# A change to a kernel

A Trainium2 kernel in raw Bass. Each change is traced through the code before it is run; then its result is given, and at the end why.

## The inputs

From the reference program:

~~~python
kernel_name = 'mk_flamingo_gated_d1_seqx_r4_d9c9ec'
~~~

The reference program's inputs, by name, type and shape:

~~~text
x: float32 [4, 512, 512]
ctx_1024: float32 [4, 512, 256]
g_xattn: float32 [1]
g_ffn: float32 [1]
L0_xattn_Wq: float32 [128, 256]
L0_xattn_bq: float32 [128]
L0_xattn_Wk: float32 [128, 256]
L0_xattn_bk: float32 [128]
L0_ffn_Wr: float32 [64, 512]
L0_ffn_router_bias: float32 [64]
L0_ffn_affinity: float32 [64, 4]
L0_ffn_te_W1: float32 [256, 512]
L0_ffn_te_b1: float32 [256]
L0_ffn_te_W2: float32 [4, 256]
L0_ffn_te_b2: float32 [4]
L0_ffn_Wg: float32 [64, 512, 128]
L0_ffn_Wu: float32 [64, 512, 128]
L0_ffn_Wd: float32 [64, 128, 512]
L0_ffn_Sg: float32 [2, 512, 512]
L0_ffn_Su: float32 [2, 512, 512]
L0_ffn_Sd: float32 [2, 512, 512]
~~~

## The kernel

This version passes the check below. Parts that the changes do not touch are left out, as marked.

~~~python
import numpy as np
import concourse.bass as bass
from concourse import mybir
from contextlib import ExitStack
B, T, D, C, DK = 4, 512, 512, 256, 128
E, F, KTOP, ND, NSH = 64, 128, 4, 4, 2
NT = B * T // 128
GMIN, GMAX = 16, 24
RANKS = B * T
RESULTS = KTOP * B * T
PAR = {}
def _layout():
    at = 0
    for name, w in (("wq", 256), ("wk", 256), ("bqk", 2), ("g", 2), ("ident", 128), ("rb", 64), ("wr", 256),
                    ("te1", 1024), ("tb1", 2), ("te2", 8), ("tb2", 4), ("aff", 256), ("iota", 64),
                    ("eoff", 64), ("half", 128), ("tri", 128), ("one", 128),
                    ("spill", 128), ("tile", 3), ("sum2", 64), ("sum4", 1), ("quad", 1)):
        PAR[name] = (at, at + w)
        at += w
    return at
PARW = _layout()
PAR0, PAR1 = PAR["wk"][1], PAR["ident"][1]
EVERY = 1
UNITS = [(0, 0, 3, 1), (1, 0, 3, 1), (1, 1, 2, 1), (3, 1, 2, 1)]
DISPATCH = (4, 12, 3)
PER_BATCH = 24
NYG = 5
STATIC_UNITS, TAIL_UNITS = 31, 16
RT, RP, CH, DW, TD = 20, 4, 22, 15, 9
LN_ORDER = [(1, 0), (1, 1), (2, 0), (1, 2), (2, 1), (1, 3), (2, 2), (2, 3)]
LN_STEPS = [5 if kind == 1 else 4 for kind, b in LN_ORDER]
class Sems:
    def __init__(self, nc, ctx):
        self.nc, self.ctx, self.all = nc, ctx, {}
    def __call__(self, name):
        if name not in self.all:
            self.all[name] = self.ctx.enter_context(self.nc.semaphore(name))
        return self.all[name]
class Chain:
    def __init__(self, e, sem, at=0):
        self.e, self.sem, self.n = e, sem, at
    def after(self, n=None):
        self.e.wait_ge(self.sem, self.n if n is None else n)
    def step(self, ins):
        ins.then_inc(self.sem, 1)
        self.n += 1
        return self.n
def shared_unit(u):
    b, r = divmod(u, PER_BATCH)
    if r < 16:
        return ("up" if r % 2 else "gate"), b, r // 2
    return ("rest" if r % 2 else "first"), b, (r - 16) // 2
def shared_group(kind, b, i):
    return 20 * b + (2 * i + (kind == "up") if kind in ("gate", "up") else 16 + i)
def first_part_banks():
    turn, done = [], [0]
    def take(name, b, n):
        turn.extend((name, b, i) for i in range(n))
    def unit(n):
        for u in range(done[0], done[0] + n):
            kind, b, i = shared_unit(u)
            if kind == "rest":
                assert len(turn) - turn.index(("first", b, i)) <= 8
            else:
                turn.append((kind, b, i))
        done[0] += n
    def qk(b):
        take("q", b, 1)
        take("k", b, 1)
    qk(0)
    qk(1)
    take("en", 0, 4)
    take("en", 1, 4)
    take("trA", 0, 4)
    take("skip", 1, 4)
    for b in range(B):
        if b:
            take("lg", b - 1, 1)
        take("xm", b, 4)
        if b + 2 < B:
            qk(b + 2)
        unit(UNITS[b][0])
        if b:
            take("pos", b - 1, 1)
        take("tr2", b, 4)
        if b + 2 < B:
            take("en", b + 2, 4)
        unit(UNITS[b][1])
        take("h1", b, 1)
        take("lgT", b, 1)
        unit(1)
        take("h2", b, 1)
        unit(UNITS[b][2] - 1)
        take("l2", b, 1)
        unit(UNITS[b][3])
    take("lg", B - 1, 1)
    unit(DISPATCH[0])
    take("pos", B - 1, 1)
    take("cnt", 0, 1)
    unit(DISPATCH[1])
    take("tab", 0, 1)
    unit(DISPATCH[2])
    return turn, {g: n for n, g in enumerate(turn)}
FIRST_UNITS = sum(sum(u) for u in UNITS) + sum(DISPATCH)
MIDDLE_UNITS = STATIC_UNITS + len(range(GMIN, GMAX + 1, EVERY))
assert FIRST_UNITS + MIDDLE_UNITS + TAIL_UNITS == PER_BATCH * B
def later_banks(place):
    order = [u for u in map(shared_unit, range(FIRST_UNITS, PER_BATCH * B)) if u[0] != "rest"]
    edge = order.index(shared_unit(FIRST_UNITS + MIDDLE_UNITS))
    where, last = {}, {}
    for n, g in enumerate(order):
        k = n % 2 if n < edge else (n - edge) % 8
        where[g] = (k, last.get(k), n >= edge)
        last[k] = g
    return where
def build(nc, x, xT_in, ctxT, par, wsh, wgu, wd, tok, out):
    fp32, i32 = mybir.dt.float32, mybir.dt.int32
    u32, bf16 = mybir.dt.uint32, mybir.dt.bfloat16
    ALU, ACT, AX = mybir.AluOpType, mybir.ActivationFunctionType, mybir.AxisListType
    ctx = ExitStack()
    with ctx:
        S = Sems(nc, ctx)
        def sb(name, shape, dt=fp32):
            return ctx.enter_context(nc.sbuf_tensor(name, shape, dt))
        P_ = sb("par_sb", [128, PARW])
        def p(name, a=0, b=None):
            lo, hi = PAR[name]
            return P_[:, lo + a:(hi if b is None else lo + b)]
        acc = sb("acc", [128, NT, D])
        xTm = sb("xTm", [128, B - 1, 4, T])
        hsm = sb("hsm", [128, 8, 512])
        shw = sb("shw", [128, NSH, 3, 4, 512])
        ar = sb("ar", [128, 17536])
        small = sb("small", [128, 96])
        info = sb("info", [128, 8], i32)
        rows_s = sb("rows_s", [128, 128], i32)
        rows_g = sb("rows_g", [128, 128], i32)
        tokid = sb("tokid", [128, KTOP, NT], i32)
        empty = rows_s
        rows_q = p("wq").bitcast(i32).rearrange("p (j n) -> p j n", j=4)
        def cut(t, a, shape):
            n = int(np.prod(shape))
            v = t[:, a:a + n]
            if len(shape) == 2:
                v = v.rearrange("p (a b) -> p a b", a=shape[0])
            return v
        xr = cut(ar, 0, [4, 512])
        cx = [cut(ar, 2048 + 1024 * i, [2, 512]) for i in range(2)]
        qks = [cut(ar, 4096, [2, 512]), cut(ar, 13312, [2, 512])]
        Am = [cut(ar, 5120 + 2048 * i, [4, 512]) for i in range(2)]
        AT = cut(ar, 9216, [4, 512])
        xn = [cut(ar, 11264 + 2048 * i, [4, 512]) for i in range(2)]
        lg, lb, ex, tmp = (cut(ar, 15360 + 256 * i, [4, E]) for i in range(4))
        Msum = ar[:, 16384:16896].bitcast(bf16).rearrange("p (a b) -> p a b", a=NT)
        Run = ar[:, 16896:17408].bitcast(bf16).rearrange("p (a b) -> p a b", a=NT)
        tri_one = ar[:, 17408:17536].bitcast(bf16)
        tri, one = tri_one[:, 0:128], tri_one[:, 128:256]
        lt = sb("lt", [128, 512])
        h1s = p("tri", 0, 256)
        xT = [xTm[:, b % 3, :, :] for b in range(B)]
        hs = [hsm[:, n, :] for n in range(8)]
        cnt = cut(ar, 15360, [6, E])
        cni = cnt[:, 4:6, :].bitcast(i32)
        two, tw2, over, rowt = (cut(ar, 15744 + 128 * i, [2, E]) for i in range(4))
        tc = cut(ar, 16256, [16, 2])
# ... lines 166 to 177 left out
        bank = [ctx.enter_context(nc.psum_tensor(f"bank{i}", [128, 512], fp32)) for i in range(8)]
        xnd = nc.dram_tensor("xnd", (NT * 128, D), fp32)
        tabd = nc.dram_tensor("tabd", (E * RANKS + 256, 1), i32)
        xnq = xnd.ap().rearrange("n (q d) -> (n q) d", q=4)
        yd = nc.dram_tensor("yd", (RESULTS + GMAX * 512, D), fp32)
# ... lines 183 to 208 left out
        def result_bank(t):
            return bank[(2, 3, 6, 7)[t % 4]]
        def whole(g):
            return 4 if g == 0 else 2 if g < GMIN else 3
        def nth_whole(g, i=0):
            return sum(map(whole, range(g))) + i
        def nth_spread(g, i=0):
            return 4 * g - nth_whole(g) + i - whole(g)
        def gathered(g, i):
            return sum(16 if i < whole(h) else 64 for h in range(g + 1))
        def bc(ap, shape):
            return ap.to_broadcast(shape)
        turn, place = first_part_banks()
        def bank_of(name, b, i=0):
            return bank[place[name, b, i] % 8]
        last_on = {n % 8: g for n, g in enumerate(turn)}
        later = later_banks(place)
        def shared_bank(kind, b, i):
            key = ("first" if kind == "rest" else kind, b, i)
            return bank_of(*key) if key in place else bank[later[key][0]]
        def ln_count(kind, b):
            return LN_ORDER.index((kind, b))
        def ln_end(n):
            return sum(LN_STEPS[:n + 1])
        def own_units(do):
            at = [0]
            def unit(n=1):
                for _ in range(n):
                    if at[0] < PER_BATCH * B:
                        do(*shared_unit(at[0]))
                        at[0] += 1
            return unit
        def group_units(g):
            return (g + 1) * STATIC_UNITS // GMIN - g * STATIC_UNITS // GMIN
        def end_units(j):
            return (j + 1) * TAIL_UNITS // NT - j * TAIL_UNITS // NT
        def tile_program(e, unit, work, last=None):
            for g in range(GMIN):
# ... lines 247 to 260 left out
        def sync_program(e):
            def load_x(b):
                e.dma_start(acc[:, 4 * b:4 * b + 4, :],
                            x[b].rearrange("(c p) d -> p c d", p=128)).then_inc(S(f"d_x{b}"), 16)
            def load_cx(b):
                if b >= 2:
                    e.wait_ge(S("qk"), 2 * (b - 2) + 2)
                for k in range(2):
                    e.dma_start(cx[b % 2][:, k, :], ctxT[b, :, k, :]).then_inc(S(f"d_cx{b % 2}{k}"), 16)
            def load_xr(b):
                if b:
                    e.wait_ge(S("xm"), 4 * b)
                e.dma_start(xr, xT_in[b]).then_inc(S("d_xr"), 16)
            def spread_A(b):
                z = b % 2
                e.wait_ge(S("at"), 2 * b + 2)
                e.wait_ge(S("ata"), 2 * b + 2)
                if b == 1:
                    e.wait_ge(S("trA"), 4)
                else:
                    e.wait_ge(S(f"d_sa{b - 1}"), 256)
                for q in range(4):
                    for j in range(4):
                        e.dma_start(Am[1 - z][32 * q:32 * q + 32, :, 128 * j:128 * j + 128],
                                    Am[z][32 * j:32 * j + 32, :, 128 * q:128 * q + 128]).then_inc(S(f"d_sa{b}"), 16)
# ... lines 286 to 314 left out
            def experts(t):
                reason = "the dispatch takes the minimum with the last expert"
                def pair(a, high):
                    return nc.values_load_multi_w_load_instructions(
                        info[t:t + 1, a:a + 2], engines=[mybir.EngineType.SP], min_val=0, max_val=high,
                        skip_runtime_bounds_check_because=reason)[1]
                return zip(pair(0, E - 1), pair(2, 1))
            def load_up(t):
                m, z = t // 2 % 2, t % 2
                if t >= 4:
                    e.wait_ge(S("eG"), t - 3)
                for c, (w, load) in enumerate(experts(t)):
                    e.dma_start(wup[4 * m + 2 * z + c], wgu[bass.ds(w, 1), :, :].rearrange("o p n -> (o p) n"),
                                cond=load).then_inc(S(f"d_wu{2 * m + z}"), 16)
            def load_down(t):
                m, z = t // 2 % 2, t % 2
                if t >= 4:
                    e.wait_ge(S("eY"), t - 3)
                for c, (w, load) in enumerate(experts(t)):
                    e.dma_start(wdn[4 * m + 2 * z + c], wd[bass.ds(w, 1), :, :].rearrange("o p n -> (o p) n"),
                                cond=load).then_inc(S(f"d_wd{2 * m + z}"), 16)
            e.wait_ge(S("xm"), 16)
            e.wait_ge(S("info"), 1)
            def work(g):
                for t in range(4 * g, 4 * g + 4):
                    load_up(t)
                if g == 1:
                    e.wait_ge(S("sh"), 36)
                if g:
                    last(g)
            def last(g):
                for t in range(4 * g - 4, 4 * g):
                    load_down(t)
            tile_program(e, lambda n=1: None, work, last)
            def load_results(j):
                if j >= NYG:
                    e.wait_ge(S("comb"), 4 * (j - NYG + 1))
                e.dma_start(yg[j % NYG], yd.ap()[512 * j:512 * j + 512, :].rearrange("(p k) d -> p k d", k=KTOP)
                            ).then_inc(S(f"d_yg{j % NYG}"), 16)
# ... lines 354 to 363 left out
        def pool_program(e):
# ... lines 365 to 367 left out
            def norm(kind, b):
                n = ln_count(kind, b)
                h = (n + 1) % 2
                m, s, r, nb = mv[:, h], rs[:, h, 0, :], rs[:, h, 1, :], rs[:, h, 2, :]
                e.wait_ge(S("ag"), 4 * n + 4)
                sd.step(e.tensor_scalar(s, m[:, :, 1], 1e-5, None, ALU.add))
                if n == 0:
                    e.wait_ge(S("mh"), 1)
                sd.after()
                sd.step(e.tensor_tensor(r, s, mhalf[:, :], ALU.pow))
                sd.after()
                if kind == 1:
                    q = slice(4 * b, 4 * b + 4)
                    if b == 0:
                        e.wait_ge(S("tanh"), 1)
                    sd.step(e.tensor_scalar(s1[:, q], r, tg1, None, ALU.mult))
                    sd.after()
                    sd.step(e.tensor_tensor(nb, m[:, :, 0], s1[:, q], ALU.mult))
                    sd.after()
                    sd.step(e.tensor_scalar(c1[:, q], nb, -1.0, None, ALU.mult))
                else:
                    sd.step(e.tensor_tensor(nb, m[:, :, 0], r, ALU.mult))
                    sd.after()
                    sd.step(e.tensor_scalar(nb, nb, -1.0, None, ALU.mult))
                assert sd.n == ln_end(n)
            def running(b):
                e.wait_ge(S("rt"), RT * (b + 1))
                for c in range(4):
                    j = 4 * b + c
                    if j == 0:
                        rp.step(e.memset(Run[:, 0, :], 0.0))
                    else:
                        rp.after()
                        rp.step(e.tensor_tensor(Run[:, j, :], Run[:, j - 1, :], Msum[:, j - 1, :], ALU.add))
            def scatter(b, first, last):
                if b == 0 and first == 0:
                    e.wait_ge(S("d_tab0"), 32)
                    e.wait_ge(S("d_tok"), 16)
                for k in range(first, last):
                    e.wait_ge(S("addr"), 4 * b + k + 1)
                    for c in range(4):
                        j = 4 * b + c
                        e.indirect_dma_start(tabd.ap()[:, :],
                                             bass.IndirectOffsetOnAxis(ap=sloti[:, k, j:j + 1], axis=0),
                                             tokid[:, k, j:j + 1], None).then_inc(S(f"d_sc{b}"), 16)
            def gather(t):
                g, i = divmod(t, 4)
                if g and i < whole(g - 1):
                    e.wait_ge(S("eT"), nth_whole(g - 1, i) + 1)
                elif g:
                    e.wait_ge(S("eV"), nth_spread(g - 1, i) + 1)
                if i < whole(g):
# ... lines 420 to 428 left out
            def store(t):
                e.wait_ge(S("eE"), t + 1)
                e.indirect_dma_start(yd.ap()[:, :], bass.IndirectOffsetOnAxis(ap=rows_s[:, t:t + 1], axis=0),
                                     ysb[t % 4], None).then_inc(S(f"d_y{t % 4}"), 16)
# ... lines 433 to 459 left out
            def gathers(g):
                for t in range(4 * g, 4 * g + 4):
                    gather(t)
            def stores(g):
                for t in range(4 * g, 4 * g + 4):
                    store(t)
            def work(g):
                if g + 1 < GMIN:
                    gathers(g + 1)
                elif g + 1 < GMAX:
                    n = e.value_load(info[0:1, 4:5], min_val=GMIN, max_val=GMAX)
                    with e.If(n > g + 1):
                        gathers(g + 1)
                if g:
                    stores(g - 1)
            def last(g):
                stores(g - 1)
                for t in range(4 * g - 4, 4 * g):
                    e.wait_ge(S(f"d_y{t % 4}"), 16 * g)
            tile_program(e, lambda n=1: None, work, last)
            e.nop().then_inc(S("yall"), 1)
        def scalar_program(e):
# ... lines 482 to 484 left out
            e.activation(small[:, 0:2], p("g"), ACT.Tanh).then_inc(S("tanh"), 1)
            def qk(b):
                e.wait_ge(S("qk"), 2 * b + 1)
                qs, ks = qks[b == 1][:, 0, :], qks[b == 1][:, 1, :]
                if b >= 2:
                    e.wait_ge(S("en"), 4 if b == 2 else 4 * b)
                e.activation(qs, bank_of("q", b)[:, :], ACT.Identity, bias=p("bqk", 0, 1)).then_inc(S("qs"), 1)
                e.wait_ge(S("qk"), 2 * b + 2)
                e.activation(ks, bank_of("k", b)[:, :], ACT.Identity, bias=p("bqk", 1, 2)).then_inc(S("ks"), 1)
            def energy(b):
                z = b % 2
                for m in range(4):
# ... lines 497 to 499 left out
                    if b:
                        e.wait_ge(S("ri"), 4 * (b - 1) + m + 1)
                    e.activation(Am[z][:, m, :], bank_of("en", b, m)[:, :], ACT.Exp, bias=nmx[:, m:m + 1],
                                 accum_out=sm[:, m:m + 1]).then_inc(S("exp"), 1)
                    if m % 2:
                        e.wait_ge(S("ri"), 4 * b + m + 1)
                        e.activation(Am[z][:, m, :], Am[z][:, m, :], ACT.Copy,
                                     scale=ri[:, m:m + 1]).then_inc(S("ata"), 1)
            def norm(kind, b):
                n = ln_count(kind, b)
                h = (n + 1) % 2
                r, nb = rs[:, h, 1, :], rs[:, h, 2, :]
                e.wait_ge(S("sd"), ln_end(n))
                if kind == 1:
                    for c in range(4):
                        a = acc[:, 4 * b + c, :]
                        e.activation(a, a, ACT.Identity,
                                     bias=c1[:, 4 * b + c:4 * b + c + 1]).then_inc(S("n1a"), 1)
                    return
                if b >= 2:
                    e.wait_ge(S("tr2"), 4 * (b - 2) + 4)
                    e.wait_ge(S(f"d_xn{b - 2}"), 16)
                e.wait_ge(S("x1"), 4 * b + 4)
                for c in range(2, 4):
                    e.activation(xn[b % 2][:, c, :], acc[:, 4 * b + c, :], ACT.Identity, bias=nb[:, c:c + 1],
                                 scale=r[:, c:c + 1]).then_inc(S("n2a"), 1)
            def turn_A(b):
                for n in range(4):
                    e.wait_ge(S("trA"), 4 * b + n + 1)
                    e.activation(AT[:, n, :], bank_of("trA", b, n)[:, :], ACT.Copy).then_inc(S("AT"), 1)
            def second_turn(b):
                for c in range(4):
                    e.wait_ge(S("tr2"), 4 * b + c + 1)
                    if c == 0 and b == B - 1:
                        e.wait_ge(S("sh"), 16)
                    e.activation(xT[b][:, :, 128 * c:128 * c + 128],
                                 bank_of("tr2", b, c)[:, :].rearrange("p (k t) -> p k t", k=4),
                                 ACT.Copy).then_inc(S("xT"), 1)
            def task_parts(b):
                e.wait_ge(S("h1"), b + 1)
                if b:
                    e.wait_ge(S("h2"), b)
                else:
                    e.wait_ge(S("tri"), 1)
                e.activation(h1s, bank_of("h1", b)[:, 0:256], ACT.Copy).then_inc(S("h1s"), 1)
            def logits(b):
                e.wait_ge(S("lgT"), b + 1)
                if b:
                    e.wait_ge(S("lg"), b)
                e.activation(lt[:, :], bank_of("lgT", b)[:, :], ACT.Copy).then_inc(S("lt"), 1)
            def task_hidden(b):
                e.wait_ge(S("h2"), b + 1)
                if b == 0:
                    e.wait_ge(S("d_par2"), 16)
                for j in range(2):
                    e.activation(small[:, 20 + 2 * b + j:21 + 2 * b + j], bank_of("h2", b)[:, j:j + 1], ACT.Gelu,
                                 bias=p("tb1", j, j + 1)).then_inc(S("gelu"), 1)
            def task_dist(b):
                e.wait_ge(S("td"), TD * b + 3)
                r = row[:, b, :]
                e.activation(r[:, 4:8], r[:, 0:4], ACT.Exp, bias=r[:, 9:10],
                             accum_out=r[:, 10:11]).then_inc(S("tde"), 1)
            def router(b):
                e.wait_ge(S("rt"), RT * b + 4)
                if b:
                    e.wait_ge(S("ch"), CH * b)
                e.activation(ex, tmp[:, :, :], ACT.Exp).then_inc(S("rexp"), 1)
            def shared(kind, b, i):
                if kind != "gate":
                    return
                g = shared_group(kind, b, i)
                e.wait_ge(S("sh"), g + 1)
                if b:
                    e.wait_ge(S("sh"), 20 * b)
                e.activation(hs[i], shared_bank(kind, b, i)[:, :], ACT.Silu).then_inc(S("silu"), 1)
            unit = own_units(shared)
            qk(0)
            qk(1)
            energy(0)
            turn_A(0)
            norm(1, 0)
            energy(1)
            norm(1, 1)
            for b in range(B):
                if b:
                    router(b - 1)
                norm(2, b)
                if b + 2 < B:
                    qk(b + 2)
                unit(UNITS[b][0])
                second_turn(b)
                if b + 2 < B:
                    assert UNITS[b][1] == 0
                    task_parts(b)
                    logits(b)
                    energy(b + 2)
                else:
                    unit(UNITS[b][1])
                    task_parts(b)
                    logits(b)
                unit(1)
                task_hidden(b)
                unit(UNITS[b][2] - 1)
                task_dist(b)
                if b + 2 < B:
                    norm(1, b + 2)
                unit(UNITS[b][3])
            router(3)
            unit(sum(DISPATCH))
            def turned(t):
                g, i = divmod(t, 4)
                e.wait_ge(S("eT"), nth_whole(g, i) + 1)
                if g:
                    e.wait_ge(S("eG"), t - 3)
                e.activation(xgT[i], bank[2 + i % 2][:, :].rearrange("p (k t) -> p k t", k=4),
                             ACT.Copy).then_inc(S("eX"), 1)
            def gated(t):
                e.wait_ge(S("eG"), t + 1)
                if t >= 2:
                    e.wait_ge(S("eH"), t - 1)
                e.activation(sg[t % 2], bank[4 + t % 2][:, 0:128], ACT.Silu).then_inc(S("eS"), 1)
            def work(g):
                for i in range(whole(g)):
                    turned(4 * g + i)
                for t in range(4 * g, 4 * g + 4):
                    gated(t)
            tile_program(e, unit, work)
            e.activation(small[:, 80:81], small[:, 0:1], ACT.Copy).then_inc(S("endA"), 1)
            for j in range(NT):
                unit(end_units(j))
        def vector_program(e):
            e.memset(empty[:, :], RESULTS).then_inc(S("zero"), 1)
            def norm(kind, b):
                n = ln_count(kind, b)
                h = (n + 1) % 2
                m, r = mv[:, h], rs[:, h, 1, :]
                if n >= 2:
                    k0, b0 = LN_ORDER[n - 2]
                    if k0 == 1:
                        e.wait_ge(S("sd"), ln_end(n - 2))
                    else:
                        e.wait_ge(S("n2a"), 2 * b0 + 2)
                        e.wait_ge(S("n2d"), 2 * b0 + 2)
                for c in range(4):
                    if kind == 1:
                        if c == 0:
                            e.wait_ge(S(f"d_x{b}"), 16)
                    else:
                        e.wait_ge(S("x1"), 4 * b + c + 1)
                    if n:
                        e.wait_ge(S("ag"), 4 * (n - 1) + c + 1)
                    e.bn_stats(stats[:, c, :], acc[:, 4 * b + c, :]).then_inc(S("bn"), 1)
                    e.wait_ge(S("bn"), 4 * n + c + 1)
                    e.bn_aggr(m[:, c, :], stats[:, c, :]).then_inc(S("ag"), 1)
                if kind == 2:
                    e.wait_ge(S("sd"), ln_end(n) - 2)
                    if b >= 2:
                        e.wait_ge(S("tr2"), 4 * (b - 2) + 4)
                        e.wait_ge(S(f"d_xn{b - 2}"), 16)
                    for c in range(2):
                        e.tensor_scalar(xn[b % 2][:, c, :], acc[:, 4 * b + c, :], m[:, c, 0:1], r[:, c:c + 1],
                                        ALU.subtract, ALU.mult).then_inc(S("n2d"), 1)
            def energy(b):
                z = b % 2
                def highest(m):
                    e.wait_ge(S("en"), 4 * b + m + 1)
                    if b:
                        e.wait_ge(S("nmx"), 4 * (b - 1) + m + 1)
                    e.reduce_max(mx[:, m:m + 1], bank_of("en", b, m)[:, :], AX.X).then_inc(S("mx"), 1)
                    e.wait_ge(S("mx"), 4 * b + m + 1)
                    if b:
                        e.wait_ge(S("exp"), 4 * (b - 1) + m + 1)
                    e.tensor_scalar(nmx[:, m:m + 1], mx[:, m:m + 1], -1.0, None, ALU.mult).then_inc(S("nmx"), 1)
                highest(0)
                for m in range(4):
                    if m < 3:
                        highest(m + 1)
                    e.wait_ge(S("exp"), 4 * b + m + 1)
                    if b:
                        if m % 2:
# ... lines 680 to 687 left out
            def turn_A(b):
                e.wait_ge(S(f"d_sa{b}"), 256)
                e.wait_ge(S("xm"), 4 * b)
                for m in range(4):
                    e.transpose(AT[:, :, 128 * m:128 * m + 128].rearrange("p k (j s) -> p k j s", j=4),
                                Am[1 - b % 2][:, m, :].rearrange("p (j k f) -> p k j f", j=4, k=4)
                                ).then_inc(S("AT"), 1)
            def mixed(b):
                for c in range(4):
                    a = acc[:, 4 * b + c, :]
                    e.wait_ge(S("xm"), 4 * b + c + 1)
                    e.wait_ge(S("n1a"), 4 * b + c + 1)
                    e.scalar_tensor_tensor(a, bank_of("xm", b, c)[:, :], s1[:, 4 * b + c:4 * b + c + 1], a, ALU.mult,
                                           ALU.add).then_inc(S("x1"), 1)
            def second_turn(b):
                xm = small[:, 4 + 4 * b:8 + 4 * b]
                for c in range(4):
                    e.wait_ge(S("xT"), 4 * b + c + 1)
                    if b and c == 0:
                        e.wait_ge(S("xms"), 6 * b)
                    e.tensor_reduce(xp[:, c, :], xT[b][:, :, 128 * c:128 * c + 128], AX.X, ALU.add).then_inc(S("xms"), 1)
                e.wait_ge(S("xms"), 6 * b + 4)
                e.tensor_reduce(xm, xp[:, :, :].rearrange("p c k -> p k c"), AX.X, ALU.add).then_inc(S("xms"), 1)
                e.wait_ge(S("xms"), 6 * b + 5)
                e.tensor_scalar(xm, xm, 1.0 / T, None, ALU.mult).then_inc(S("xms"), 1)
            td = Chain(e, S("td"))
            def task_dist(b):
# ... lines 715 to 728 left out
                for n in range(1, 4):
                    td.after()
                    td.step(e.scalar_tensor_tensor(d, aff[0:1, n, :], r[:, 12 + n:13 + n], d, ALU.mult, ALU.add))
            rt = Chain(e, S("rt"))
            ch = Chain(e, S("ch"))
            def router(b):
                pb = bank_of("lg", b)
                iota = bc(p("iota").unsqueeze(1), [128, 4, E])
                def index(k):
                    return bc(i8f[:, 4 * b:4 * b + 4, k:k + 1], [128, 4, E])
                e.wait_ge(S("lg"), b + 1)
                if b:
                    ch.after()
                rt.step(e.tensor_copy(lg[:, :, :], pb[:, 0:256].rearrange("p (c e) -> p c e", c=4)))
                rt.after()
                t0 = rt.step(e.tensor_tensor(lb[:, :, :], lg[:, :, :], bc(p("rb").unsqueeze(1), [128, 4, E]), ALU.add))
                rt.step(e.tensor_reduce(rmx[:, :], lg[:, :, :], AX.X, ALU.max))
                rt.after()
                if b:
                    e.wait_ge(S("rexp"), b)
                rt.step(e.tensor_tensor(tmp[:, :, :], lg[:, :, :], bc(rmx[:, :].unsqueeze(2), [128, 4, E]),
                                        ALU.subtract))
                for c in range(4):
                    rt.after(t0)
                    rt.step(e.max(v8[:, c, :], lb[:, c, :]))
                    rt.after()
                    rt.step(e.max_index(i8[:, c, :], v8[:, c, :], lb[:, c, :]))
                rt.after()
                rt.step(e.tensor_copy(i8f[:, 4 * b:4 * b + 4, :], i8[:, :, :]))
                M = Msum[:, 4 * b:4 * b + 4, :]
                for k in range(4):
                    rt.after()
                    rt.step(e.tensor_tensor(M if k == 0 else lg, iota, index(k), ALU.is_equal))
                    if k:
                        rt.after()
                        rt.step(e.tensor_tensor(M, M, lg, ALU.add))
                assert rt.n == RT * (b + 1)
            def ranked(b):
                e.wait_ge(S("pos"), b + 1)
                rt.after()
                ch.step(e.tensor_tensor(lb, bank_of("pos", b)[:, 0:256].rearrange("p (c e) -> p c e", c=4),
                                        bc(p("eoff").unsqueeze(1), [128, 4, E]), ALU.add))
            def chosen(b, first, last):
                if first == 0:
                    e.wait_ge(S("rexp"), b + 1)
                    ch.step(e.tensor_reduce(Zs[:, 4 * b:4 * b + 4], ex, AX.X, ALU.add))
                for k in range(first, last):
                    q = slice(4 * b, 4 * b + 4)
                    ch.after()
                    ch.step(e.tensor_tensor(lg, bc(p("iota").unsqueeze(1), [128, 4, E]),
                                            bc(i8f[:, 4 * b:4 * b + 4, k:k + 1], [128, 4, E]), ALU.is_equal))
                    ch.after()
                    ch.step(e.tensor_tensor(tmp, lg, lb, ALU.mult))
                    ch.after()
                    ch.step(e.tensor_reduce(slot[:, k, q], tmp, AX.X, ALU.add))
                    ch.after()
                    e.tensor_copy(sloti[:, k, q], slot[:, k, q]).then_inc(S("addr"), 1)
                    ch.step(e.tensor_tensor(tmp, lg, ex, ALU.mult))
                    ch.after()
                    ch.step(e.tensor_reduce(Es[:, k, q], tmp, AX.X, ALU.add))
                assert ch.n == CH * b + 2 + 5 * last
            def shared(kind, b, i):
                if kind == "up":
# ... lines 792 to 795 left out
                if kind == "rest":
# ... lines 797 to 799 left out
                    if b < 3:
                        e.wait_ge(S("x1"), 4 * b + i + 1)
                    elif i < 3:
                        e.wait_ge(S("comb"), 4 * done[0])
                    else:
# ... lines 805 to 810 left out
            def dispatch():
                def t(i):
                    return tc[:, i, :]
                def one_of(i, n=0):
                    return tc[:, i, n:n + 1]
                def wide(ap):
                    return bc(ap.unsqueeze(2), [128, 2, E])
                def along(ap):
                    return bc(ap.unsqueeze(1), [128, 2, E])
                m8, jt, j0 = (p("tile", i, i + 1) for i in range(3))
                ti = tc.bitcast(i32)
                pc = bank_of("cnt", 0)
                e.wait_ge(S("cnt"), 1)
                ch.after()
                dp.step(e.tensor_scalar(cni[:, 0, :], pc[:, 0:64], 63.0, None, ALU.add))
                dp.after()
                dp.step(e.tensor_scalar(cni[:, 1, :], cni[:, 0, :], 6, None, ALU.arith_shift_right))
                dp.after()
                dp.step(e.tensor_scalar(cnt[:, 0, :], cni[:, 1, :], 0.0, None, ALU.max))
                src, step = 0, 1
                while step < 64:
                    dst = 1 if src != 1 else 2
                    dp.after()
                    dp.step(e.tensor_copy(cnt[:, dst, 0:step], cnt[:, src, 0:step]))
                    dp.step(e.tensor_tensor(cnt[:, dst, step:64], cnt[:, src, step:64], cnt[:, src, 0:64 - step],
                                            ALU.add))
                    src, step = dst, 2 * step
                incl, halves = cnt[:, src, :], cnt[:, 0, :]
                unit(2)
                dp.after()
# ... lines 841 to 893 left out
            def weighting():
                dp.after()
                ch.after()
                dw.step(e.reciprocal(wz[:, 0, :], Zs[:, :]))
                for k in range(4):
# ... lines 899 to 921 left out
            for b in range(B):
# ... lines 923 to 926 left out
                if b + 1 < B:
                    turn_A(b + 1)
                unit(UNITS[b][0])
                if b:
                    ranked(b - 1)
                second_turn(b)
                if b + 2 < B:
                    energy(b + 2)
                unit(UNITS[b][1])
                if b:
                    chosen(b - 1, 0, 2)
                unit(UNITS[b][2])
                task_dist(b)
                if b + 2 < B:
                    norm(1, b + 2)
                if b:
                    chosen(b - 1, 2, 4)
                unit(UNITS[b][3])
            router(3)
            unit(DISPATCH[0])
            ranked(3)
            chosen(3, 0, 4)
            unit(3)
            dispatch()
            unit(DISPATCH[1] - 5)
            row_tables()
            unit(DISPATCH[2])
            def spread(t):
                g, i = divmod(t, 4)
                e.wait_ge(S(f"d_g{i}"), gathered(g, i))
                if g:
                    e.wait_ge(S("eG"), t - 3)
                e.transpose(xgT[i].rearrange("p k (j s) -> p k j s", j=4),
                            xg[i].rearrange("p (j f k) -> p k j f", j=4, k=4)).then_inc(S("eV"), 1)
            def hidden_turned(g):
                e.wait_ge(S("eHT"), g + 1)
                if g:
                    e.wait_ge(S("eY"), 4 * g)
                e.tensor_copy(hT, bank[5][:, :]).then_inc(S("eHX"), 1)
            def hidden(t):
                e.wait_ge(S("eS"), t + 1)
                if t >= 4:
                    e.wait_ge(S("eHT"), t // 4)
                e.tensor_tensor(hh[t % 4], sg[t % 2], bank[4 + t % 2][:, 128:256], ALU.mult).then_inc(S("eH"), 1)
            def lowered(t):
                e.wait_ge(S("eY"), t + 1)
                if t >= 4:
                    e.wait_ge(S(f"d_y{t % 4}"), 16 * (t // 4))
                e.tensor_copy(ysb[t % 4], result_bank(t)[:, :]).then_inc(S("eE"), 1)
            def work(g):
                for i in range(whole(g), 4):
                    spread(4 * g + i)
                if g:
                    hidden_turned(g - 1)
                for t in range(4 * g, 4 * g + 4):
                    hidden(t)
                if g:
                    for t in range(4 * g - 4, 4 * g):
                        lowered(t)
                if g == 2:
                    weighting()
            def last(g):
                hidden_turned(g - 1)
                for t in range(4 * g - 4, 4 * g):
                    lowered(t)
            tile_program(e, unit, work, last)
            e.tensor_copy(small[:, 81:82], small[:, 0:1]).then_inc(S("endV"), 1)
            for j in range(NT):
                e.wait_ge(S(f"d_yg{j % NYG}"), 16 * (j // NYG + 1))
                for k in range(4):
                    f = 4 * j + k
                    a = acc[:, j, :]
                    if k:
                        e.wait_ge(S("comb"), f)
                    elif j < 15:
                        e.wait_ge(S("shacc"), j + 1)
                    e.scalar_tensor_tensor(a, yg[j % NYG][:, k, :], wts[:, k, j:j + 1], a, ALU.mult,
                                           ALU.add).then_inc(S("comb"), 1)
                done[0] = j + 1
                unit(end_units(j))
        def tensor_program(e):
            def emptied(name, b, i):
                return {"q": ("qs", b + 1), "k": ("ks", b + 1), "en": ("exp", 4 * b + i + 1),
                        "trA": ("AT", 4 * b + i + 1), "xm": ("x1", 4 * b + i + 1),
                        "tr2": ("xT", 4 * b + i + 1), "h1": ("h1s", b + 1), "lgT": ("lt", b + 1),
                        "h2": ("gelu", 2 * b + 2), "l2": ("td", TD * b + 1),
                        "lg": ("rt", RT * b + 1), "skip": ("exp", 4 * b + i + 1), "cnt": ("dp", 1), "pos": ("ch", CH * b + 1),
                        "tab": ("tabs", 3),
                        "gate": ("silu", 8 * b + i + 1), "up": ("hs", 8 * b + i + 1),
                        "first": ("shacc", 4 * b + i + 1)}[name]
            def take(name, b, i=0):
                n = place[name, b, i]
                if n >= 8:
                    sem, v = emptied(*turn[n - 8])
                    e.wait_ge(S(sem), v)
                return bank_of(name, b, i)
            def take_over(k):
                sem, v = emptied(*last_on[k])
                e.wait_ge(S(sem), v)
            def qk(b):
                z = b % 2
                if b == 0:
                    e.wait_ge(S("d_par0"), 16)
                pq, pk = take("q", b), take("k", b)
                e.wait_ge(S(f"d_cx{z}0"), 16 * (b // 2 + 1))
                e.matmul(pq[:, :], p("wq", 0, 128), cx[z][:, 0, :], start=True, stop=False)
                e.matmul(pk[:, :], p("wk", 0, 128), cx[z][:, 0, :], start=True, stop=False)
                e.wait_ge(S(f"d_cx{z}1"), 16 * (b // 2 + 1))
                e.matmul(pq[:, :], p("wq", 128, 256), cx[z][:, 1, :], start=False, stop=True).then_inc(S("qk"), 1)
                e.matmul(pk[:, :], p("wk", 128, 256), cx[z][:, 1, :], start=False, stop=True).then_inc(S("qk"), 1)
            def energy(b):
                qs, ks = qks[b == 1][:, 0, :], qks[b == 1][:, 1, :]
                e.wait_ge(S("qs"), b + 1)
                e.wait_ge(S("ks"), b + 1)
                for m in range(4):
                    pb = take("en", b, m)
                    e.matmul(pb[:, :], qs[:, 128 * m:128 * m + 128], ks, start=True, stop=True).then_inc(S("en"), 1)
            def four(pb, ins, sem):
                for c in range(4):
                    t = e.transpose(pb[:, 128 * c:128 * c + 128], ins[c], p("ident"))
                t.then_inc(S(sem), 1)
            def turn_A(b):
                z = b % 2
                e.wait_ge(S("d_par"), 16)
                e.wait_ge(S("at"), 2 * b + 2)
                e.wait_ge(S("ata"), 2 * b + 2)
                for n in range(4):
                    four(take("trA", b, n), [Am[z][:, m, 128 * n:128 * n + 128] for m in range(4)], "trA")
            def mixed(b):
                e.wait_ge(S("d_xr"), 16 * (b + 1))
                e.wait_ge(S("AT"), 4 * b + 4)
                for c in range(4):
                    pb = take("xm", b, c)
                    for n in range(4):
                        t = e.matmul(pb[:, :], xr[:, n, 128 * c:128 * c + 128], AT[:, n, :], start=n == 0,
                                     stop=n == 3)
                    t.then_inc(S("xm"), 1)
            def second_turn(b):
                z = b % 2
                for c in range(4):
                    if c < 2:
                        e.wait_ge(S("n2d"), 2 * b + c + 1)
                    else:
                        e.wait_ge(S("n2a"), 2 * b + c - 1)
                    four(take("tr2", b, c), [xn[z][:, c, k:512:4] for k in range(4)], "tr2")
            def task_hidden(b):
                e.wait_ge(S("xms"), 6 * b + 6)
                if b == 0:
                    e.wait_ge(S("d_par2"), 16)
                pb = take("h1", b)
                for k in range(4):
                    t = e.matmul(pb[32 * k:32 * k + 32, 0:256], bc(small[:, 4 + 4 * b + k:5 + 4 * b + k], [128, 32]),
                                 te1[:, k, :], start=True, stop=True)
                t.then_inc(S("h1"), 1)
            def logits(b):
                w0 = PAR["wr"][0]
                e.wait_ge(S("xT"), 4 * b + 4)
                pb = take("lgT", b)
                for n in range(2):
                    for h in range(2):
                        k = 2 * h + n
                        t = e.matmul(pb[64 * h:64 * h + 64, :], P_[:, w0 + 64 * k:w0 + 64 * k + 64], xT[b][:, k, :],
                                     start=n == 0, stop=n == 1)
                t.then_inc(S("lgT"), 1)
            def task_sums(b):
                e.wait_ge(S("h1s"), b + 1)
                pb = take("h2", b)
                for j in range(2):
                    t = e.matmul(pb[:, j:j + 1], h1s[:, 128 * j:128 * j + 128], p("sum4"), start=True, stop=True)
                t.then_inc(S("h2"), 1)
            def task_dist(b):
                e.wait_ge(S("gelu"), 2 * b + 2)
                pb = take("l2", b)
                for j in range(2):
                    t = e.matmul(pb[0:1, 0:4], small[:, 20 + 2 * b + j:21 + 2 * b + j], te2[:, j, :], start=j == 0,
                                 stop=j == 1)
                t.then_inc(S("l2"), 1)
            def router(b):
                e.wait_ge(S("lt"), b + 1)
                e.wait_ge(S("td"), TD * b + 9)
                pb = take("lg", b)
                e.matmul(pb[:, 0:256], p("half")[0:1, :], bc(row[:, b, 16:80].unsqueeze(1), [1, 4, E]), start=True,
                         stop=False)
                for c in range(4):
                    t = e.matmul(pb[:, 64 * c:64 * c + 64], lt[:, 128 * c:128 * c + 128], p("sum2"), start=False,
                                 stop=c == 3)
                t.then_inc(S("lg"), 1)
            def shared(kind, b, i):
                pb = shared_bank(kind, b, i)
                if (kind, b, i) in place:
                    take(kind, b, i)
                elif kind != "rest":
                    k, old, at_end = later[kind, b, i]
                    if old:
                        sem, v = emptied(*old)
                        e.wait_ge(S(sem), v)
                    elif at_end:
                        e.wait_ge(S("endA"), 1)
                        e.wait_ge(S("endV"), 1)
                    else:
                        take_over(k)
                if kind in ("gate", "up"):
                    s, c = divmod(i, 4)
                    e.wait_ge(S("xT"), 4 * b + 4)
                    e.wait_ge(S(f"d_sh{s}"), 16)
                    for k in range(4):
                        t = e.matmul(pb[:, :], shw[:, s, int(kind == "up"), k, 128 * c:128 * c + 128], xT[b][:, k, :],
                                     start=k == 0, stop=k == 3)
                    t.then_inc(S("sh"), 1)
                else:
                    e.wait_ge(S("hs"), 8 * b + (4 if kind == "first" else 8))
                    for n in (range(4) if kind == "first" else range(4, 8)):
                        t = e.matmul(pb[:, :], hs[n][:, 128 * i:128 * i + 128], shw[:, n // 4, 2, n % 4, :],
                                     start=n == 0, stop=n == 7)
                    if kind == "rest":
                        t.then_inc(S("sh"), 1)
            unit = own_units(shared)
            def ranks(b):
                e.wait_ge(S("tri"), 1)
                e.wait_ge(S("rt"), RT * (b + 1))
                e.wait_ge(S("rp"), RP * (b + 1))
                pb = take("pos", b)
                q = slice(4 * b, 4 * b + 4)
                e.matmul(pb[:, 0:256], tri, Msum[:, q, :], start=True, stop=False)
                e.matmul(pb[:, 0:256], one, Run[:, q, :], start=False, stop=True).then_inc(S("pos"), 1)
            def counts():
                pc = take("cnt", 0)
                e.matmul(pc[:, 0:64], one, Run[:, NT - 1, :], start=True, stop=False)
                e.matmul(pc[:, 0:64], one, Msum[:, NT - 1, :], start=False, stop=True).then_inc(S("cnt"), 1)
            def row_tables():
                e.wait_ge(S("rowt"), 2)
                pb = take("tab", 0)
                slots = two.rearrange("p a b -> p (a b)")
                e.transpose(pb[:, 0:128], slots, p("ident"))
                late = p("ident").rearrange("p (g i) -> p g i", i=4)[:, :, 2:4]
                for j in range(4):
                    t = e.matmul(pb[:, 128 + 64 * j:192 + 64 * j].rearrange("p (g i) -> p g i", i=2),
                                 slots4[:, j, :, :].rearrange("p q s -> p (q s)"), late,
                                 start=True, stop=True)
                t.then_inc(S("tabT"), 1)
            qk(0)
            qk(1)
            energy(0)
            energy(1)
            turn_A(0)
            for b in range(B):
                if b:
                    router(b - 1)
                mixed(b)
                if b + 2 < B:
                    qk(b + 2)
                unit(UNITS[b][0])
                if b:
                    ranks(b - 1)
                second_turn(b)
                if b + 2 < B:
                    energy(b + 2)
                unit(UNITS[b][1])
                task_hidden(b)
                logits(b)
                unit(1)
                task_sums(b)
                unit(UNITS[b][2] - 1)
                task_dist(b)
                unit(UNITS[b][3])
            router(3)
            unit(DISPATCH[0])
            ranks(3)
            counts()
            unit(DISPATCH[1])
            row_tables()
            unit(DISPATCH[2])
            def turn_tile(t):
                g, i = divmod(t, 4)
                e.wait_ge(S(f"d_g{i}"), gathered(g, i))
                if i >= 2:
                    e.wait_ge(S("eX"), nth_whole(g, i - 2) + 1)
                elif g:
                    e.wait_ge(S("eX"), nth_whole(g))
                else:
                    take_over(2 + i)
                if g >= 2 and i < 2:
                    e.wait_ge(S("eE"), t - 7)
                four(bank[2 + i % 2], [xg[i][:, k:512:4] for k in range(4)], "eT")
            def up_tile(t):
                g, i = divmod(t, 4)
                xx, pb = xgT[i], bank[4 + t % 2]
                e.wait_ge(S(f"d_wu{i}"), 32 * (g + 1))
                if i < whole(g):
                    e.wait_ge(S("eX"), nth_whole(g, i) + 1)
                else:
                    e.wait_ge(S("eV"), nth_spread(g, i) + 1)
                if t >= 2:
                    e.wait_ge(S("eH"), t - 1)
                else:
                    take_over(4 + t)
                if g and i == 1:
                    e.wait_ge(S("eHX"), g)
                for k in range(4):
                    for c in range(2):
                        m = e.matmul(pb[64 * c:64 * c + 64, 0:256], xx[:, k, 64 * c:64 * c + 64],
                                     wup[2 * i + c][:, 256 * k:256 * k + 256], start=k == 0, stop=k == 3)
                m.then_inc(S("eG"), 1)
            def turn_hidden(g):
                e.wait_ge(S("eH"), 4 * g + 4)
                four(bank[5], hh, "eHT")
            def down_tile(t):
                g, i = divmod(t, 4)
                e.wait_ge(S(f"d_wd{i}"), 32 * (g + 1))
                e.wait_ge(S("eHX"), g + 1)
                if i >= 2 and g:
                    e.wait_ge(S("eE"), t - 3)
                elif i >= 2:
                    take_over(4 + i)
                for c in range(2):
                    m = e.matmul(result_bank(t)[64 * c:64 * c + 64, :], hT[:, 128 * i + 64 * c:128 * i + 64 * c + 64],
                                 wdn[2 * i + c], start=True, stop=True)
                m.then_inc(S("eY"), 1)
            def down(g, turns):
                e.wait_ge(S("eX"), turns)
                for t in range(4 * g, 4 * g + 4):
                    down_tile(t)
            def work(g):
                t = 4 * g
                turn_tile(t)
                turn_tile(t + 1)
                if g:
                    turn_hidden(g - 1)
                for i in range(2, whole(g)):
                    turn_tile(t + i)
                for i in range(4):
                    up_tile(t + i)
                if g:
                    down(g - 1, nth_whole(g + 1))
            def last(g):
                turn_hidden(g - 1)
                down(g - 1, nth_whole(g))
# ... lines 1264 to 1268 left out
        def _(e):
            sync_program(e)
        @block.gpsimd
        def _(e):
            pool_program(e)
        @block.scalar
        def _(e):
            scalar_program(e)
        @block.vector
        def _(e):
            vector_program(e)
        @block.tensor
        def _(e):
            tensor_program(e)
def kernel(**inputs):
# ... lines 1284 to 1288 left out
    def put(name, v):
        lo, hi = PAR[name]
        par[:, lo:hi] = np.broadcast_to(v, (128, hi - lo))
    def rows(m, k):
        return m.reshape(k, 128, -1).transpose(1, 0, 2).reshape(128, -1)
# ... lines 1294 to 1311 left out
    put("sum2", np.tile(np.eye(64, dtype=f), (2, 1)))
# ... lines 1313 to 1331 left out
    args = [nc.dram_tensor(n, v.shape, mybir.dt.from_np(v.dtype), kind="ExternalInput").ap()
            for n, v in arrays.items()]
    o = nc.dram_tensor("out_0", (B, T, D), mybir.dt.float32, kind="ExternalOutput").ap()
# ... lines 1335 to 1338 left out
~~~

## The check

Each version is built for the chip and then run in the instruction-level simulator with its race detector on. The run must end, and the outputs must be finite and agree with the reference within bounds. A version can fail by a data race, a semaphore race, a deadlock, NaN or inf, wrong values, a read of memory that it has not written, or a refusal by the build. The simulator fills memory that was never written with NaN and refuses most reads of bytes that still belong to an earlier tile. The race detector takes semaphore waits and drains, with what follows from them, as order. Queue order serves between TensorE's matmuls and transposes, except in the row-tile case below; on another engine it does not order a compute instruction's write after an earlier compute instruction's read, whatever the distance. It also counts as data races, when nothing orders them, two engines on one PSUM bank and 32-partition quadrant, reads included; two matmuls from different row tiles of one tiling mode into one bank and quadrant; and two Pool instructions in which different Q7 cores both read or both write the same 16 partitions, the cores being counted from each operand's start partition. A wait on an engine's compute instruction covers its earlier compute instructions. Most reads of SBUF or PSUM bytes last written under another tensor's name are refused, padding included.

## Change 1, to the kernel above

~~~diff
--- before.py
+++ after.py
@@ -21,11 +21,11 @@
 PARW = _layout()
 PAR0, PAR1 = PAR["wk"][1], PAR["ident"][1]
 EVERY = 1
-UNITS = [(0, 0, 3, 1), (1, 0, 3, 1), (1, 1, 2, 1), (3, 1, 2, 1)]
+UNITS = [(0, 0, 3, 1), (2, 0, 3, 1), (2, 1, 2, 1), (3, 1, 2, 1)]
 DISPATCH = (4, 12, 3)
 PER_BATCH = 24
 NYG = 5
-STATIC_UNITS, TAIL_UNITS = 31, 16
+STATIC_UNITS, TAIL_UNITS = 29, 16
 RT, RP, CH, DW, TD = 20, 4, 22, 15, 9
 LN_ORDER = [(1, 0), (1, 1), (2, 0), (1, 2), (2, 1), (1, 3), (2, 2), (2, 3)]
 LN_STEPS = [5 if kind == 1 else 4 for kind, b in LN_ORDER]
@@ -77,13 +77,16 @@
         if b:
             take("lg", b - 1, 1)
         take("xm", b, 4)
-        if b + 2 < B:
-            qk(b + 2)
+        if b == 0:
+            qk(2)
+            qk(3)
         unit(UNITS[b][0])
         if b:
             take("pos", b - 1, 1)
         take("tr2", b, 4)
-        if b + 2 < B:
+        if b == 0:
+            turn.extend([("en", 2, 0), ("en", 2, 1), ("hold q", 3, 0), ("hold k", 3, 0), ("en", 2, 2), ("en", 2, 3)])
+        elif b + 2 < B:
             take("en", b + 2, 4)
         unit(UNITS[b][1])
         take("h1", b, 1)
@@ -584,10 +587,12 @@
                 if b:
                     router(b - 1)
                 norm(2, b)
-                if b + 2 < B:
-                    qk(b + 2)
+                if b == 0:
+                    qk(2)
                 unit(UNITS[b][0])
                 second_turn(b)
+                if b == 0:
+                    qk(3)
                 if b + 2 < B:
                     assert UNITS[b][1] == 0
                     task_parts(b)
@@ -1010,7 +1015,8 @@
                         "trA": ("AT", 4 * b + i + 1), "xm": ("x1", 4 * b + i + 1),
                         "tr2": ("xT", 4 * b + i + 1), "h1": ("h1s", b + 1), "lgT": ("lt", b + 1),
                         "h2": ("gelu", 2 * b + 2), "l2": ("td", TD * b + 1),
-                        "lg": ("rt", RT * b + 1), "skip": ("exp", 4 * b + i + 1), "cnt": ("dp", 1), "pos": ("ch", CH * b + 1),
+                        "lg": ("rt", RT * b + 1), "skip": ("exp", 4 * b + i + 1),
+                        "hold q": ("qs", b + 1), "hold k": ("ks", b + 1), "cnt": ("dp", 1), "pos": ("ch", CH * b + 1),
                         "tab": ("tabs", 3),
                         "gate": ("silu", 8 * b + i + 1), "up": ("hs", 8 * b + i + 1),
                         "first": ("shacc", 4 * b + i + 1)}[name]
@@ -1173,8 +1179,9 @@
                 if b:
                     router(b - 1)
                 mixed(b)
-                if b + 2 < B:
-                    qk(b + 2)
+                if b == 0:
+                    qk(2)
+                    qk(3)
                 unit(UNITS[b][0])
                 if b:
                     ranks(b - 1)
~~~

### Trace

1. The hunks, in order.
- `UNITS` gains one shared unit in the first slot of batches 1 and 2, and `STATIC_UNITS` goes from 31 to 29. This moves shared matmuls and their banks.
- `first_part_banks` places q3 and k3 in pass b=0, adds "hold q" and "hold k" between the `en` entries of batch 2, and drops q3/k3 from b=1.
- `scalar_program` runs `qk(3)` in pass 0, after `second_turn(0)`.
- `emptied` learns the hold names, with values `qs` 4 and `ks` 4.
- `tensor_program` runs `qk(2)` and `qk(3)` in pass 0, after `mixed(0)`.

2. Unit totals. The sums are 4+6+6+7 = 23, and `DISPATCH` adds 19, so `FIRST_UNITS` = 42. `MIDDLE_UNITS` = 29+9 = 38, and 42+38+16 = 96 = 24*4. The assert holds. The edge of `later_banks` is unit 80 = (3, r=8), a gate, so `order.index` finds it. The scalar assertion `UNITS[b][1] == 0` holds for b = 0 and 1.

3. The turn list by hand. q0 k0 q1 k1 are 0-3, en0 4-7, en1 8-11, trA0 12-15, skip1 16-19, xm0 20-23, q2 24, k2 25, q3 26, k3 27. Then tr2(0) 28-31, en(2,0) 32, en(2,1) 33, hold q 34, hold k 35, en(2,2) 36, en(2,3) 37, h1 38, lgT 39, gate0 40, h2 41, up0 42, gate1 43, l2 44, up1 45. The tensor program takes its groups in this order; skip and hold entries are never taken.

4. Does writing q3 into bank 2 meet an old reader? Place 26 waits on turn[18] = skip(1,2), that is `exp` ≥ 7, and place 27 on `exp` ≥ 8. These are the last exponentials reading en(1,2) and en(1,3), in banks 2 and 3. Scalar issues `energy(1)` before its loop, so the values arrive without the new matmuls.

5. Does q3 stay intact until scalar reads it? Banks 2 and 3 are next written at 42 and 43. Those takes look at turn[34] and turn[35], so they wait `qs` ≥ 4 and `ks` ≥ 4, raised by the scalar reads of q3 and k3. Without the holds, en(2,2) would have taken bank 2 at place 34. It goes to 36, bank 4, waiting on tr2(0,0), `xT` ≥ 1; en(2,3) in bank 5 waits `xT` ≥ 2.

6. The buffer `qks[0]` serves b = 0, 2 and 3. Can `qk(3)` overwrite q2 too soon? Scalar waits `e.wait_ge(S("en"), 4 if b == 2 else 4 * b)`, so `en` ≥ 12: all four matmuls of batch 2 have completed. `energy(2)` itself waited for `qs` ≥ 3 and `ks` ≥ 3, so the older writes are ordered too.

7. Does that wait form a circle? Scalar in pass 0 runs `norm(2,0)`, `qk(2)`, `second_turn(0)`, `qk(3)`. Tensor runs `mixed(0)`, `qk(2)`, `qk(3)`, `second_turn(0)`, `energy(2)`. The latter needs `qs` 3, `ks` 3, `xT` 1 and 2, all before scalar's `qk(3)`. So `en` reaches 12 while scalar waits, with no return edge. Count `qk`: batch 2 gives 5 and 6, batch 3 gives 7 and 8, matching `2 * b + 1` and `2 * b + 2`.

8. The `cx[1]` source: tensor waits `d_cx10` and `d_cx11` ≥ 32 before `second_turn(0)`. The load is `load_cx(3)`, which needs only `qk` ≥ 4, from batch 1. Its call lies in left-out lines of `sync_program`. If the queue put it behind `spread_A(2)`, whose wait is `at` ≥ 6, tensor would stop, because `energy(2)` follows `qk(3)`. Behind `spread_A(1)` or `load_xr(1)` it would be harmless: their `at` ≥ 4, `ata` ≥ 4, `trA` ≥ 4 and `xm` ≥ 4 come earlier. The printed lines do not settle the place; this stays a residual hang risk.

9. The rest of pass 0. gate0 at 40 waits `exp` 9, h2 waits `exp` 10, l2 `exp` 11, up1 `exp` 12. Scalar reaches `energy(2)` after `task_parts(0)` and `logits(0)`, whose h1 and lgT matmuls are at 38 and 39, ahead of gate0. No circle follows.

10. Pass 1: lg0 46, xm1 47-50, gate2 51, up2 52, pos0 53, tr2(1) 54-57, en3 58-61. up2 waits turn[44] = l2(0), `td` ≥ 1, from vector's pass 0. Vector now finishes up2 before `ranked(0)`, while tensor issues gate2 and up2 right after `mixed(1)`. en3 waits `x1` 8, `silu` 3, `hs` 3 and `ch` 1; all are issued on scalar or vector before their own `energy(3)`. Its qs and ks were made in pass 0.

11. Passes 2 and 3. Units 10-15 end batch 0's gates and ups in pass 2. Pass 3 begins with first0, rest0, first1 at places 95 and 96, pos2 at 97, tr2(3) at 98-101, then rest1. At rest1 the assert sees a distance of 6 ≤ 8. lgT3 at 103 reuses bank 7 and waits `shacc` ≥ 1; vector's `unit(3)` performs rest0 before its `second_turn(3)`. Scalar's overwrite of `xT[0]` by batch 3 waits `sh` ≥ 16, reached before pass 3.

12. Could an earlier `rest` update of `acc` meet a reader? For batch 0, vector's `norm(2, 1)` waited `n2a` ≥ 2 of `(2, 0)`; for batch 1, `norm(2, 2)` did so for `(2, 1)`. Both precede the new positions: rest(0,0) in pass 3, rest(1,0) in the last dispatch units. Parts of `shared` are left out.

13. Dispatch. rest3 and three units of batch 1 follow lg3 at 108; gate(1,0) is 109, pos3 112, cnt 113, up(1,1) 114 through gate(1,7) 125, tab 126, up(1,7) 127, first(1,0) 128. gate(1,5) at 121 waits `dp` ≥ 1; vector has consumed only units through 29 by then, all issued earlier by tensor. rest(1,0) waits `hs` 16, whose vector step is unit 39, after the tensor `row_tables`.

14. Hand-over. Last uses: bank 0 first(1,0), 1 gate(1,5), 2 up(1,5), 3 gate(1,6), 4 up(1,6), 5 gate(1,7), 6 tab, 7 up(1,7). `take_over` reads the same list. Later shared groups begin with first(1,1) on bank 0, waiting `shacc` 5. `sh` ≥ 36 in the sync program's `work(1)` needs batch 1's gates and ups, all done by unit 39. `group_units` sums to 29 over 16 groups, reaching unit 71 as before.

15. Weighing. No printed line gives a race or wrong value. The riskiest new access is q3 and k3 resting in banks 2 and 3 through `energy(2)`; the hold entries, with `qs` 4 and `ks` 4, close it, and `en` ≥ 12 closes the `qks[0]` overwrite. The only open matter is the unseen place of `load_cx(3)`, which could only cause a hang. The forecast is a pass.

Verdict before the run: it passes the check (chance of passing: 80 in 100).

### Result

The version passed the check. It also gave the right result on a Trainium2 chip.

## Why change 1 passed

A near version deadlocked:

~~~text
DeadlockException: Deadlock detected!
simulate(): machine quiescent with 27 timeline(s) still parked — deadlock:
  core 0 I-100: parked on SemWait { wait: SyncWait { sync_type: semaphore, id: 110, ant_name: Some("at"), wait_mode: sem_ge_imm, wait_value: Some(6), wait_reg: None }, receive_overhead_ns: 0 }
  core 0 I-10567: parked on SemWait { wait: SyncWait { sync_type: semaphore, id: 180, ant_name: Some("exp"), wait_mode: sem_ge_imm, wait_value: Some(9), wait_reg: None }, receive_overhead_ns: 11 }
  core 0 I-12765: parked on SemWait { wait: SyncWait { sync_type: semaphore, id: 177, ant_name: Some("qs"), wait_mode: sem_ge_imm, wait_value: Some(4), wait_reg: None }, receive_overhead_ns: 29 }
[cut]
~~~

From that version to this one:

~~~diff
--- before.py
+++ after.py
@@ -85,5 +85,7 @@
             take("pos", b - 1, 1)
         take("tr2", b, 4)
-        if b + 2 < B:
+        if b == 0:
+            turn.extend([("en", 2, 0), ("en", 2, 1), ("hold q", 3, 0), ("hold k", 3, 0), ("en", 2, 2), ("en", 2, 3)])
+        elif b + 2 < B:
             take("en", b + 2, 4)
         unit(UNITS[b][1])
@@ -1014,5 +1016,6 @@
                         "tr2": ("xT", 4 * b + i + 1), "h1": ("h1s", b + 1), "lgT": ("lt", b + 1),
                         "h2": ("gelu", 2 * b + 2), "l2": ("td", TD * b + 1),
-                        "lg": ("rt", RT * b + 1), "skip": ("exp", 4 * b + i + 1), "cnt": ("dp", 1), "pos": ("ch", CH * b + 1),
+                        "lg": ("rt", RT * b + 1), "skip": ("exp", 4 * b + i + 1),
+                        "hold q": ("qs", b + 1), "hold k": ("ks", b + 1), "cnt": ("dp", 1), "pos": ("ch", CH * b + 1),
                         "tab": ("tabs", 3),
                         "gate": ("silu", 8 * b + i + 1), "up": ("hs", 8 * b + i + 1),
~~~

The change could most easily have broken in banks 2 and 3. q3 and k3 sit there from places 26 and 27 until scalar's `qk(3)` copies them. That copy overwrites `qks[0]`, so it first waits `en` ≥ 12: `e.wait_ge(S("en"), 4 if b == 2 else 4 * b)`. All four energy matmuls of batch 2 must therefore run without needing those banks.

The hold entries take places 34 and 35, which puts en(2,2) and en(2,3) at 36 and 37, banks 4 and 5. They wait on turn[28] and turn[29], `xT` ≥ 1 and 2, which scalar raises in `second_turn(0)` before `qk(3)`. The next writers of banks 2 and 3, at 42 and 43, wait `qs` ≥ 4 and `ks` ≥ 4.

The near version lacks the holds. There en(2,2) is place 34 and waits on turn[26], q3, so `qs` ≥ 4. Only `qk(3)` raises that, and it waits for en(2,3): a cycle. The message shows the `qs` ≥ 4 wait, likely tensor's. The `exp` ≥ 9 wait is likely vector's in `energy(2)`, and `at` ≥ 6 fits `spread_A(2)`. Scalar's `en` ≥ 12 wait is not in the printed part.

The deciding rule comes from the code: `take` waits for the release of `turn[n - 8]`.

The trace in hindsight. The forecast was right. Step 7, with the new places found in step 5, decided it: en(2,2) and en(2,3) wait only on `xT` 1 and 2, ahead of scalar's `qk(3)`. Step 5 found that en(2,2) would be place 34 without the holds, but did not go on to the cycle that this makes, `qs` ≥ 4 against `en` ≥ 12.

Step 8 left open where `load_cx(3)` stands in left-out lines; the pass in the simulator and the right result on the chip settle that it does not hang there. Steps 12 and 13 rested partly on left-out lines of `shared`, `dispatch` and `row_tables`.

To carry over. When a matmul is moved earlier in a rotating bank order, find the group that reuses its bank and check that the evacuating copy does not itself wait for that group. If it does, one cure is to skip the bank in that round, and its next user must still wait for the copy.
